# A change to a kernel

A Trainium2 kernel in raw Bass. Each change is traced through the code before it is run; then its result is given, and at the end why.

## The inputs

The reference program's inputs, by name, type and shape:

~~~text
x: float32 [1250, 512]
src: int32 [41250]
dst: int32 [41250]
edge_weight: float32 [41250]
L0_gnn_W1: float32 [512, 512]
L0_gnn_b1: float32 [512]
L0_gnn_W2: float32 [512, 512]
L0_gnn_b2: float32 [512]
L0_ffn_ln_scale: float32 [512]
L0_ffn_ln_bias: float32 [512]
L0_ffn_shared_in_w: float32 [2048, 512]
L0_ffn_shared_out_w: float32 [512, 1024]
L0_ffn_shared_out_b: float32 [512]
L0_ffn_expert_in_w: float32 [2048, 512]
L0_ffn_expert_out_weight: float32 [8, 512, 1024]
L0_ffn_expert_out_bias: float32 [8, 512]
L0_ffn_group_gate_w: float32 [2, 512]
L0_ffn_expert_gate_w: float32 [8, 512]
L0_ffn_group_bias: float32 [2]
L0_ffn_expert_bias: float32 [8]
~~~

## The kernel

This version passes the check below. Parts that the changes do not touch are left out, as marked.

~~~python
import concourse.bass as bass
from concourse import mybir
from contextlib import ExitStack
NODES, DIM, EDGES = 1250, 512, 41250
PT = 125
NT = NODES // PT
CT = DIM // 128
CH = 128
NCH = 324
CG = NCH // 3
DW = 16
NWIN = -(-NODES // DW)
DPAD = NWIN * DW
SLO = NODES // 2
HW2 = 313
SLP = 2 * HW2
KEYS = 2 * DW
NQ = 4
AHEAD = 2
NB = 4
HID = 1024
NE = 8
WS = 64.0
HS = 16.0
LNEPS = 1e-5
def gnn_ffn_kernel(nc, io, out, debug=None):
    f32, i32, i16 = mybir.dt.float32, mybir.dt.int32, mybir.dt.int16
    bf16, f16 = mybir.dt.bfloat16, mybir.dt.float16
    ALU = mybir.AluOpType
    ACT = mybir.ActivationFunctionType
    AX = mybir.AxisListType
    ds = bass.ds
    ctx = ExitStack()
    with ctx:
        size_of = {f32: 4, i32: 4, i16: 2, bf16: 2, f16: 2}
        base = 16512
        class Region:
            def __init__(self, start, size):
                self.at, self.end, self.start = start, start + size, start
            def __call__(self, name, shape, dt):
                n = size_of[dt]
                for s in shape[1:]:
                    n *= s
                t = nc.alloc_sbuf_tensor_at(name, shape, dt, offset=self.at)
                self.at += -(-n // 32) * 32
                assert self.at <= self.end, (name, self.at - self.start, self.end - self.start)
                return t
        def region(size):
            nonlocal base
            r = Region(base, size)
            base += size
            return r
        keep = region(20480 + 8704+256)
        slots = region(NE * 16384)
        share = region(40960)
        stage = region(212832 - base + 16512)
        def pb(name, banks=1, dt=f32):
            n = 512 * banks if dt == f32 else 1024 * banks
            return ctx.enter_context(nc.psum_tensor(name, [128, n], dt))
        def sem(name):
            return ctx.enter_context(nc.semaphore(name))
        x_sb = keep("x_sb", [PT, NT, DIM], f32)
        identf = keep("identf", [128, 128], f32)
        ident = keep("ident", [128, 128], f16)
        onesf = keep("onesf", [CG, NWIN], f32)
        AT_h = nc.alloc_sbuf_tensor_at("AT_h", [PT, NT, 2, DPAD], f16, offset=slots.start)
        AT_l = nc.alloc_sbuf_tensor_at("AT_l", [PT, NT, 2, DPAD], f16, offset=slots.start + NT * 2 * DPAD * 2)
        slots.at += NT * 2 * DPAD * 2 * 2
        e_src = share("e_src", [CH, NCH], i32)
        e_dst = share("e_dst", [CH, NCH], i32)
        e_w = share("e_w", [CH, NCH], f32)
        dst_c = share("dst_c", [CG, 3, CH], i32)
        slo_f = share("slo_f", [CH, NCH], f32)
        key_f = share("key_f", [CH, NCH], f32)
        wq = share("wq", [CH, NCH, NQ], bf16)
        scr0 = share("scr0", [CH, NCH], f32)
        scr1 = share("scr1", [CH, NCH], f32)
        oh_src = share("oh_src", [CH, NB * SLP], bf16)
        oh_key = share("oh_key", [CH, NB * 128], bf16)
        iota_s = share("iota_s", [CH, SLP], i16)
        iota_k = share("iota_k", [CH, NWIN * KEYS], i16)
        R = [share(f"R{i}", [128, SLP], f32) for i in range(2)]
        T = [slots(f"T{i}", [PT, 5 * 2 * KEYS], f32) for i in range(2)]
        comb = slots("comb", [128, 2 * KEYS], f32)
        tri = slots("tri", [128, 128], f32)
        dmm = slots("dmm", [CG, 6], f32)
        diag = slots("diag", [CG, 6, CG], f32)
        c_up = share("c_up", [NWIN, NCH], f32)
        c_dn = share("c_dn", [NWIN, NCH], f32)
        hit = slots("hit", [NWIN, NCH], f32)
        hit2 = slots("hit2", [NWIN, NCH], f32)
        wlim = slots("wlim", [NWIN, 2], f32)
        rcol = slots("rcol", [NWIN, 4], f32)
        pmark = keep("pmark", [1, 1], f32)
        amark = keep("amark", [1, 2], f32)
        scr_mark = keep("scr_mark", [1, 4], f32)
        rng = keep("rng", [1, NWIN * 4], i32)
        g_share = Region(share.start, 40960)
        xs = g_share("xs", [PT, NT, 2, DIM], f16)
        aggT = g_share("aggT", [128, CT, 2, NODES], f16)
        W = [slots(f"W{i}", [128, CT, 2, DIM], f16) for i in range(2)]
        xt = [slots(f"xt{i}", [PT, DIM], f32) for i in range(2)]
        raw = [stage(f"raw{i}", [128, 1024], f32) for i in range(2)]
        f_share = Region(share.start, 40960)
        zf = f_share("zf", [PT, NT, DIM], f32)
# ... lines 106 to 108 left out
        f_slots = Region(slots.start, NE * 16384)
# ... lines 110 to 136 left out
        e4 = [keep(f"e4_{i}", [PT, NT, 4], f32) for i in range(4)]
        r1 = [keep(f"r1_{i}", [PT, NT], f32) for i in range(5)]
        i4 = keep("i4", [PT, 4], f32)
        psR = [pb(f"psR{i}", 2) for i in range(2)]
        psT = [pb(f"psT{i}") for i in range(2)]
        psX = [pb(f"psX{i}") for i in range(2)]
        s_edge = [sem(f"s_edge{i}") for i in range(4)]
        s_const = sem("s_const")
        s_pc = sem("s_pc")
        s_vc = sem("s_vc")
# ... lines 147 to 151 left out
        oh_ready = sem("oh_ready")
        oh_free = sem("oh_free")
        r_full = sem("r_full")
        r_copied = sem("r_copied")
        t_full = sem("t_full")
        t_copied = sem("t_copied")
        at_hi = sem("at_hi")
        at_ready = sem("at_ready")
        s_dbg = sem("s_dbg")
        s_x = sem("s_x")
        s_bias = sem("s_bias")
        s_small = sem("s_small")
# ... lines 164 to 200 left out
        SPANS = [(0, 500), (500, 500), (1000, 250)]
        P_W, P_IN, P_OUT, P_EXP = 0, 4, 20, 24
        block = ctx.enter_context(nc.Block())
        @block.sync
        def _(sp):
            sp.dma_start(e_dst[:, :], io["e_dst"]).then_inc(s_edge[0], 16)
            sp.dma_start(dst_c[:, :, :], io["dst_c"]).then_inc(s_edge[1], 16)
            sp.dma_start(e_src[:, :], io["e_src"]).then_inc(s_edge[2], 16)
            sp.dma_start(e_w[:, :], io["e_w"]).then_inc(s_edge[3], 16)
            sp.dma_start(x_sb[:, :, :], io["x"]).then_inc(s_x, 16)
            for dst_t, name in ((b_bc[0], "b1"), (b_bc[1], "b2"), (gb10, "gb10")):
                sp.dma_start(dst_t[:, :], io[name].partition_broadcast(PT)).then_inc(s_small, 16)
            sp.dma_start(lnw[:, :, :], io["lnw"]).then_inc(s_small, 16)
            sp.dma_start(gate_raw[:, :, :], io["gate"]).then_inc(s_small, 16)
            def piece(i, p, src):
                if not isinstance(p, int) or p >= 2:
                    sp.wait_ge(w_lo, p - 1)
                sp.dma_start(raw[i][:, :], src).then_inc(s_w[i], 16)
            for p in range(P_EXP):
                name, q = ("gw", p) if p < P_IN else ("inw", p - P_IN) if p < P_OUT else ("outw", p - P_OUT)
                piece(p % 2, p, io[name][q])
            sp.wait_ge(w_lo, P_OUT + 1)
            sp.dma_start(bias9[:, :], io["bias9"]).then_inc(s_bias, 16)
            with sp.Fori(0, NE) as e:
                for q in range(4):
                    piece(q % 2, e * 4 + (P_EXP + q), io["expw"][ds(e, 1), q].rearrange("o p n -> (o p) n"))
            sp.wait_ge(s_final, NT)
            sp.dma_start(out.rearrange("(t p) n -> p t n", p=PT), x_sb[:, :, :]).then_inc(s_out, 16)
            sp.wait_ge(s_out, 16)
            if debug is not None:
                sp.wait_ge(at_ready, AHEAD + NWIN)
                sp.dma_start(debug["AT"][0], AT_h[:, :, :, :]).then_inc(s_dbg, 16)
                sp.dma_start(debug["AT"][1], AT_l[:, :, :, :]).then_inc(s_dbg, 16)
                sp.wait_ge(s_dbg, 32)
                sp.wait_ge(s_rng, 1)
                sp.dma_start(debug["rng"].rearrange("a (w k) -> a w k", k=4)[:, :, 0:3], rng[:, :].rearrange("a (w k) -> a w k", k=4)[:, :, 0:3]).then_inc(s_dbg, 16)
                sp.wait_ge(s_dbg, 48)
        @block.gpsimd
        def _(pool):
            g = nc.gpsimd
            g.memset(identf[:, :], 0.0).then_inc(s_pc, 1)
            g.memset(comb[:, :], 0.0).then_inc(s_pc, 1)
            g.memset(tri[:, :], 1.0).then_inc(s_pc, 1)
            g.memset(onesf[:, :], 1.0).then_inc(s_const, 1)
            pool.wait_ge(s_pc, 1)
            g.affine_select(out=identf[:, :], in_=identf[:, :], compare_op=ALU.not_equal, fill=1.0, base=0,
                            pattern=[[-1, 128]], channel_multiplier=1).then_inc(s_const, 1)
            pool.wait_ge(s_pc, 3)
            g.affine_select(out=tri[:, :], in_=tri[:, :], compare_op=ALU.is_gt, fill=0.0, base=0,
                            pattern=[[1, 128]], channel_multiplier=-1).then_inc(s_const, 1)
            g.iota(c_up[:, :], [[1, NCH]], base=1, channel_multiplier=0,
                   allow_small_or_imprecise_dtypes=True).then_inc(s_const, 1)
            g.iota(c_dn[:, :], [[-1, NCH]], base=NCH, channel_multiplier=0,
                   allow_small_or_imprecise_dtypes=True).then_inc(s_const, 1)
            g.iota(wlim[:, :], [[DW - 1, 2]], base=0, channel_multiplier=DW,
                   allow_small_or_imprecise_dtypes=True).then_inc(s_const, 1)
            g.iota(iota_s[:, :], [[1, SLP]], base=0, channel_multiplier=0,
                   allow_small_or_imprecise_dtypes=True).then_inc(s_const, 1)
            g.iota(iota_k[:, :], [[1, NWIN * KEYS]], base=0, channel_multiplier=0,
                   allow_small_or_imprecise_dtypes=True).then_inc(s_const, 1)
            g.iota(i4[:, :], [[-1, 4]], base=4, channel_multiplier=0,
                   allow_small_or_imprecise_dtypes=True).then_inc(s_const, 1)
            pool.wait_ge(s_pc, 2)
            cv = comb[:, :].rearrange("p (s m d) -> p m s d", s=2, m=2)
            n = 3
            for q in range(NQ):
                for s in range(2):
                    v = cv[:, 1 if q == NQ - 1 else 0, s, :]
                    last = g.affine_select(out=v, in_=v, compare_op=ALU.not_equal, fill=1.0,
                                           base=-(q * KEYS + s * DW), pattern=[[-1, DW]], channel_multiplier=1)
                    n += 1
                    last.then_inc(s_pc, 1)
                    pool.wait_ge(s_pc, n)
            g.tensor_copy(ident[:, :], identf[:, :]).then_inc(s_const, 1)
            def split(i, w):
                pool.wait_ge(t_copied, AHEAD + w + 1)
                src = T[i][:, :].rearrange("p (j m d) -> p j m d", m=2, d=DW)
                hi = AT_h[:, :, :, ds(w * DW, DW)]
                lo = AT_l[:, :, :, ds(w * DW, DW)]
                g.tensor_copy(hi, src).then_inc(at_hi, 1)
                pool.wait_ge(at_hi, w + 1)
                g.tensor_tensor(lo, src, hi, ALU.subtract).then_inc(at_ready, 1)
            g.memset(pmark[:, :], 0.0).then_inc(at_ready, AHEAD)
            split(0, 0)
            with pool.Fori(0, (NWIN - 1) // 2) as i:
                split(1, 2 * i + 1)
                split(0, 2 * i + 2)
        @block.vector
        def _(dve):
            v = nc.vector
            steps = [0]
            def link(ins):
                ins.then_inc(s_vc, 1)
                steps[0] += 1
                dve.wait_ge(s_vc, steps[0])
            def split_lo(i, p, dst):
                dve.wait_ge(w_hi, p + 1)
                v.scalar_tensor_tensor(dst[1], raw[i][:, :].rearrange("p (a n) -> p a n", a=dst[1].shape[1]), WS,
                                       dst[0], ALU.mult, ALU.subtract).then_inc(w_lo, 1)
            def rsqrt(vin, n, calls=[0]):
                vin.then_inc(s_sqin, 1)
                calls[0] += 1
                dve.wait_ge(s_sqin, calls[0])
                dve.wait_ge(s_sqout, calls[0])
                link(v.reciprocal(rx[:, 0:n], rw[:, 0:n]))
                link(v.tensor_tensor(rw[:, 0:n], rx[:, 0:n], rx[:, 0:n], ALU.mult))
                link(v.tensor_tensor(rw[:, 0:n], rw[:, 0:n], rv[:, 0:n], ALU.mult))
                link(v.tensor_scalar(rw[:, 0:n], rw[:, 0:n], -0.5, 1.5, ALU.mult, ALU.add))
                link(v.tensor_tensor(rx[:, 0:n], rx[:, 0:n], rw[:, 0:n], ALU.mult))
            def row_stats(src):
                for t in range(NT):
                    last = v.bn_stats(st6[:, t, :], src[:, t, :])
                link(last)
                for t in range(NT):
                    last = v.bn_aggr(mv[:, t, :], st6[:, t, :])
                link(last)
                rsqrt(v.tensor_scalar(rv[:, 0:NT], mv[:, :, 1], LNEPS, None, ALU.add), NT)
            dve.wait_ge(s_edge[1], 16)
            v.tensor_reduce(dmm[:, 0:3], dst_c[:, :, :], AX.X, ALU.min).then_inc(s_vc, 1)
            link(v.tensor_reduce(dmm[:, 3:6], dst_c[:, :, :], AX.X, ALU.max))
            steps[0] += 1
            dve.wait_ge(s_vc, steps[0])
            dve.wait_ge(s_const, 2)
            for k in range(6):
                v.tensor_scalar(diag[:, k, :], identf[0:CG, 0:CG], dmm[:, k:k + 1], None, ALU.mult).then_inc(s_dmm, 1)
            dve.wait_ge(s_edge[2], 16)
            dve.wait_ge(s_edge[0], 16)
            dlow, srcf, shi = scr0, scr1, slo_f
            v.tensor_single_scalar(dlow[:, :].bitcast(i32), e_dst[:, :], DW - 1, op=ALU.bitwise_and).then_inc(s_vc, 1)
            steps[0] += 1
            link(v.tensor_copy(srcf[:, :], e_src[:, :]))
# ... lines 332 to 335 left out
            dve.wait_ge(s_bc, 2)
            dve.wait_ge(s_const, 6)
            link(v.tensor_scalar(hit[:, :], psX[1][0:NWIN, 0:NCH], wlim[:, 0:1], None, ALU.is_ge))
            link(v.scalar_tensor_tensor(hit[:, :], psX[0][0:NWIN, 0:NCH], wlim[:, 1:2], hit[:, :], ALU.is_le, ALU.mult))
            v.tensor_tensor(hit2[:, :], hit[:, :], c_dn[:, :], ALU.mult).then_inc(s_vc, 1)
            steps[0] += 1
            link(v.tensor_tensor(hit[:, :], hit[:, :], c_up[:, :], ALU.mult))
            v.tensor_reduce(rcol[:, 0:1], hit2[:, :], AX.X, ALU.max).then_inc(s_vc, 1)
            steps[0] += 1
            link(v.tensor_reduce(rcol[:, 1:2], hit[:, :], AX.X, ALU.max))
            link(v.tensor_scalar(rcol[:, 2:3], rcol[:, 0:1], -1.0, float(NCH), ALU.mult, ALU.add))
            link(v.tensor_scalar(rcol[:, 2:3], rcol[:, 2:3], float(NCH - 3), None, ALU.min))
            link(v.tensor_tensor(rcol[:, 3:4], rcol[:, 1:2], rcol[:, 2:3], ALU.subtract))
            v.tensor_scalar(rcol[:, 3:4], rcol[:, 3:4], 3.0, None, ALU.max).then_inc(s_rcol, 1)
            dve.wait_ge(s_edge[3], 16)
            link(v.memset(wq[:, :, NQ - 1], 1.0))
            link(v.tensor_copy(wq[:, :, 0], e_w[:, :]))
            link(v.tensor_tensor(scr0[:, :], e_w[:, :], wq[:, :, 0], ALU.subtract))
            link(v.tensor_copy(wq[:, :, 1], scr0[:, :]))
            link(v.tensor_tensor(scr0[:, :], scr0[:, :], wq[:, :, 1], ALU.subtract))
            link(v.tensor_copy(wq[:, :, 2], scr0[:, :]))
            dve.wait_ge(s_rrow, 1)
            v.tensor_copy(rng[0:1, :].rearrange("p (w k) -> p k w", k=4)[:, 0:3, :],
                          psX[0][0:1, 0:3 * NWIN].rearrange("p (k w) -> p k w", k=3)).then_inc(s_rng, 1)
            dve.wait_ge(s_rng, 1)
            for p in range(P_IN):
# ... lines 362 to 366 left out
                                        ALU.subtract))
            link(v.memset(ones16[:, :], 1.0))
            dve.wait_ge(s_const, 10)
            v.memset(scr1[:, 0:1], 0.0).then_inc(oh_free, NB)
            with dve.Fori(0, NWIN) as w:
                c0 = dve.value_load(rng[0:1, ds(4 * w, 1)], min_val=0, max_val=NCH - 3)
                cnt = dve.value_load(rng[0:1, ds(4 * w + 1, 1)], min_val=3, max_val=NCH)
                n0 = dve.value_load(rng[0:1, ds(4 * w + 2, 1)], min_val=0, max_val=NCH * NWIN)
                with dve.Fori(0, cnt) as k:
                    c = dve.snap(c0 + k).with_bounds(min_val=0, max_val=NCH - 1)
                    slot = dve.snap((n0 + k) % NB, min_val=0, max_val=NB - 1)
                    dve.wait_ge(oh_free, n0 + k + 1)
                    v.tensor_scalar(oh_src[:, ds(slot * SLP, SLP)], iota_s[:, :], slo_f[:, ds(c, 1)], None,
                                    ALU.is_equal)
                    v.scalar_tensor_tensor(
                        oh_key[:, ds(slot * 128, 128)].rearrange("p (q k) -> p q k", q=NQ),
                        iota_k[:, ds(w * KEYS, KEYS)].unsqueeze(1).to_broadcast([CH, NQ, KEYS]),
                        key_f[:, ds(c, 1)],
                        wq[:, ds(c, 1), :].rearrange("p o q -> p (o q)").unsqueeze(2).to_broadcast([CH, NQ, KEYS]),
                        ALU.is_equal, ALU.mult).then_inc(oh_ready, 1)
            dve.wait_ge(s_x, 16)
            row_stats(x_sb)
            link(v.tensor_copy(rs[:, :], rx[:, 0:NT]))
# ... lines 390 to 398 left out
            def rows_lo(i, t, n):
                dve.wait_ge(xs_hi, n + 1)
                v.tensor_tensor(xs[:, ds(t, 1), 1, :].rearrange("p o n -> p (o n)"), xt[i][:, :],
                                xs[:, ds(t, 1), 0, :].rearrange("p o n -> p (o n)"), ALU.subtract).then_inc(xs_lo, 1)
            for t in range(NT):
                if t >= 2:
# ... lines 405 to 434 left out
            def in_piece(p):
                k, q = divmod(p - P_IN, 8)
                c, half = divmod(q, 2)
                wh = inW[1 - k][:, c:c + 1, :, half * 1024:half * 1024 + 1024]
                return wh[:, :, 0, :], wh[:, :, 1, :]
# ... lines 440 to 457 left out
            def flat_lo(t):
                dve.wait_ge(fl_hi, t + 1)
                v.tensor_tensor(flatT[:, :, 1, t * PT:(t + 1) * PT], vt[t % 2][:, :].rearrange("p (c n) -> p c n", c=CT),
                                flatT[:, :, 0, t * PT:(t + 1) * PT], ALU.subtract).then_inc(fl_lo, 1)
# ... lines 462 to 478 left out
            def wide(a):
                return a[:, :].unsqueeze(2).to_broadcast([PT, NT, 4])
# ... lines 481 to 495 left out
            def top(best, onehot):
                link(v.tensor_reduce(best[:, :], pr[:, :, :], AX.X, ALU.max))
                link(v.tensor_tensor(cand[:, :, :], pr[:, :, :], wide(best), ALU.is_equal))
                link(v.tensor_tensor(cand[:, :, :], cand[:, :, :], i4b, ALU.mult))
                link(v.tensor_reduce(den[:, :], cand[:, :, :], AX.X, ALU.max))
                link(v.tensor_tensor(onehot, cand[:, :, :], wide(den), ALU.is_equal))
# ... lines 502 to 539 left out
            def out_piece(slot, q):
                wh = outW[slot][:, 2 * q:2 * q + 2, :, :]
                return wh[:, :, 0, :], wh[:, :, 1, :]
# ... lines 543 to 554 left out
            def expert_tile(i, e, t, n):
                dve.wait_ge(out_full, 2 * NT + n + 1)
                dve.wait_ge(out_read, 2 * NT + n)
                xv = x_sb[:, ds(t, 1), :].rearrange("p o n -> p (o n)")
                return v.scalar_tensor_tensor(xv, psX[i][0:PT, :], comb8[:, ds(t, 1), ds(e, 1)].rearrange("p o n -> p (o n)"),
                                              xv, ALU.mult, ALU.add)
# ... lines 561 to 575 left out
        def _(pe):
            t = nc.tensor
            pe.wait_ge(s_dmm, 6)
            pe.wait_ge(s_const, 2)
            for k in range(6):
                last = t.matmul(psX[k // 3][0:NWIN, (k % 3) * CG:(k % 3 + 1) * CG], onesf[0:CG, 0:NWIN],
                                diag[:, k, :], start=True, stop=True)
                if k % 3 == 2:
                    last.then_inc(s_bc, 1)
            pe.wait_ge(s_rcol, 1)
            pe.wait_ge(s_const, 3)
            t.matmul(psX[0][0:1, 0:NWIN], rcol[:, 2:3], identf[0:NWIN, 0:NWIN], start=True, stop=True)
            t.matmul(psX[0][0:1, NWIN:2 * NWIN], rcol[:, 3:4], identf[0:NWIN, 0:NWIN], start=True, stop=True)
            t.matmul(psX[0][0:1, 2 * NWIN:3 * NWIN], rcol[:, 3:4], tri[0:NWIN, 0:NWIN], start=True,
                     stop=True).then_inc(s_rrow, 1)
            pe.wait_ge(s_rng, 1)
            pe.wait_ge(s_const, 10)
            def window(i, w):
                pe.wait_ge(r_copied, w + 1)
                cnt = pe.value_load(rng[0:1, ds(4 * w + 1, 1)], min_val=3, max_val=NCH)
                n0 = pe.value_load(rng[0:1, ds(4 * w + 2, 1)], min_val=0, max_val=NCH * NWIN)
                def step(k, start, stop):
                    slot = pe.snap((n0 + k) % NB, min_val=0, max_val=NB - 1)
                    pe.wait_ge(oh_ready, n0 + k + 1)
                    for h in range(2):
                        last = t.matmul(psR[i][:, h * 512:h * 512 + HW2], oh_key[:, ds(slot * 128, 128)],
                                        oh_src[:, ds(slot * SLP + h * HW2, HW2)], start=start, stop=stop)
                    last.then_inc(oh_free, 1)
                    return last
                step(0, True, False)
                with pe.Fori(1, cnt - 1) as k:
                    step(k, False, False)
                step(cnt - 1, False, True)
                t.matmul(psX[1][:, 0:1], ident[:, :], ident[:, 0:1], start=True, stop=True).then_inc(r_full, 1)
            def combine(i, w):
                pe.wait_ge(r_copied, AHEAD + w + 1)
                pe.wait_ge(t_copied, w + 1)
                for j in range(5):
                    last = t.matmul(psT[i][0:PT, j * 64:j * 64 + 64], R[i][:, j * PT:(j + 1) * PT], comb[:, :],
                                    start=True, stop=True)
                last.then_inc(t_full, 1)
            t.matmul(psX[1][:, 0:1], ident[:, :], ident[:, 0:1], start=True, stop=True).then_inc(t_full, AHEAD)
            window(0, 0)
            with pe.Fori(0, (NWIN - 1) // 2) as i:
                window(1, 2 * i + 1)
                combine(0, 2 * i)
                window(0, 2 * i + 2)
                combine(1, 2 * i + 1)
            combine(0, NWIN - 1)
            pe.wait_ge(at_ready, AHEAD + NWIN)
            with pe.Fori(0, NT) as j:
                for m in range(2):
                    for k in range(2 * NT):
                        A = (AT_h, AT_l)[k % 2]
                        last = t.matmul(psX[0][0:PT, ds(j + m * NT, 1)], A[:, k // 2, m, ds(j * PT, PT)],
                                        ones16[:, :], start=(k == 0), stop=(k == 2 * NT - 1))
            t.matmul(psX[1][:, 0:1], ident[:, :], ident[:, 0:1], start=True, stop=True).then_inc(s_deg, 1)
            def aggregate(layer):
                pe.wait_ge(xs_lo, (layer + 1) * NT)
# ... lines 635 to 745 left out
        def _(act):
            a = nc.scalar
            def split_hi(i, p, dst):
                act.wait_ge(s_w[i], (p // 2 + 1) * 16)
                a.activation(dst, raw[i][:, :].rearrange("p (a n) -> p a n", a=dst.shape[1]), ACT.Copy,
                             scale=WS).then_inc(w_hi, 1)
            for p in range(P_IN):
                split_hi(p % 2, p, W[p // 2][:, 2 * (p % 2):2 * (p % 2) + 2, 0, :])
            def evac_r(i, w):
                act.wait_ge(r_full, w + 1)
                act.wait_ge(t_full, w + 1)
                a.activation(R[i][:, :].rearrange("p (h s) -> p h s", h=2),
                             psR[i][:, :].rearrange("p (h s) -> p h s", h=2)[:, :, 0:HW2],
                             ACT.Copy).then_inc(r_copied, 1)
            def evac_t(i, w):
                act.wait_ge(t_full, AHEAD + w + 1)
                act.wait_ge(at_ready, w + 1)
                a.activation(T[i][:, :], psT[i][0:PT, 0:320], ACT.Copy).then_inc(t_copied, 1)
            act.wait_ge(s_const, 10)
            a.activation(amark[:, 0:1], ident[0:1, 0:1], ACT.Copy).then_inc(t_copied, AHEAD)
            a.activation(amark[:, 1:2], ident[0:1, 0:1], ACT.Copy).then_inc(r_copied, AHEAD)
            evac_r(0, 0)
            with act.Fori(0, (NWIN - 1) // 2) as i:
                evac_r(1, 2 * i + 1)
                evac_t(0, 2 * i)
                evac_r(0, 2 * i + 2)
                evac_t(1, 2 * i + 1)
            evac_t(0, NWIN - 1)
            def sqrt(n, calls):
                act.wait_ge(s_sqin, calls)
                a.activation(rw[:, 0:n], rv[:, 0:n], ACT.Sqrt).then_inc(s_sqout, 1)
            def rows_hi(layer):
                for t in range(NT):
                    act.wait_ge(xt_ready, layer * NT + t + 1)
                    a.activation(xs[:, t, 0, :], xt[t % 2][:, :], ACT.Copy).then_inc(xs_hi, 1)
            def agg_high(layer):
                for c in range(CT):
                    ps = agg_ps[c % 2]
                    act.wait_ge(agg_full, layer * CT + c + 1)
                    a.activation(aggT[:, c, 0, 0:1000].rearrange("p (a n) -> p a n", a=2),
                                 ps[0][:, :].rearrange("p (a n) -> p a n", a=2)[:, :, 0:500], ACT.Copy)
                    a.activation(aggT[:, c, 0, 1000:NODES], ps[1][:, 0:250], ACT.Copy).then_inc(agg_hi, 1)
            sqrt(NT, 1)
            sqrt(2 * NT, 2)
# ... lines 790 to 825 left out
            with act.Fori(0, NE // 2 - 1) as ep:
                for u in range(2):
                    act.wait_ge(out_full, ep * (2 * NT) + (2 * NT + (u + 1) * NT))
                    for q in range(4):
                        act.wait_ge(s_w[q % 2], ep * 64 + ((P_EXP + 8 + 4 * u + q) // 2 + 1) * 16)
                        a.activation(outW[1 + u][:, 2 * q:2 * q + 2, 0, :], raw[q % 2][:, :].rearrange("p (a n) -> p a n", a=2),
                                     ACT.Copy, scale=WS).then_inc(w_hi, 1)
_OUT_ROWS = NODES
DEBUG = False
def kernel(**inputs):
# ... lines 836 to 840 left out
    arrays, io = {}, {}
    def give(name, a):
        a = np.ascontiguousarray(a)
        arrays[f"in_{name}"] = a
        io[name] = nc.dram_tensor(f"in_{name}", a.shape, _mybir.dt.from_np(a.dtype), kind="ExternalInput").ap()
    def padded(a, fill):
        return np.concatenate([a, np.full(NCH * CH - EDGES, fill, a.dtype)])
    src, dst = padded(inputs["src"], 4000), padded(inputs["dst"], 2 * NODES)
    give("e_src", src.reshape(NCH, CH).T)
    give("e_dst", dst.reshape(NCH, CH).T)
    give("e_w", padded(inputs["edge_weight"], 0).reshape(NCH, CH).T)
    give("dst_c", dst.reshape(3, CG, CH).transpose(1, 0, 2))
    give("x", inputs["x"].reshape(NT, PT, DIM).transpose(1, 0, 2))
    give("b1", inputs["L0_gnn_b1"])
    give("b2", inputs["L0_gnn_b2"])
# ... lines 856 to 867 left out
    out = nc.dram_tensor("out_0_dram", (_OUT_ROWS, DIM), _mybir.dt.float32, kind="ExternalOutput").ap()
    dbg = None
    if DEBUG:
        at = nc.dram_tensor("dbg_AT", (2, PT, NT, 2, DPAD), _mybir.dt.float16, kind="ExternalOutput").ap()
        rg = nc.dram_tensor("dbg_rng", (1, NWIN * 4), _mybir.dt.int32, kind="ExternalOutput").ap()
# ... lines 873 to 877 left out
~~~

## The check

Each version is built for the chip and then run in the instruction-level simulator with its race detector on. The run must end, and the outputs must be finite and agree with the reference within bounds. A version can fail by a data race, a semaphore race, a deadlock, NaN or inf, wrong values, a read of memory that it has not written, or a refusal by the build. The simulator fills memory that was never written with NaN and refuses most reads of bytes that still belong to an earlier tile. The race detector takes semaphore waits and drains, with what follows from them, as order. Queue order serves between TensorE's matmuls and transposes, except in the row-tile case below; on another engine it does not order a compute instruction's write after an earlier compute instruction's read, whatever the distance. It also counts as data races, when nothing orders them, two engines on one PSUM bank and 32-partition quadrant, reads included; two matmuls from different row tiles of one tiling mode into one bank and quadrant; and two Pool instructions in which different Q7 cores both read or both write the same 16 partitions, the cores being counted from each operand's start partition. A wait on an engine's compute instruction covers its earlier compute instructions. Most reads of SBUF or PSUM bytes last written under another tensor's name are refused, padding included.

## Change 1, to the kernel above

~~~diff
--- before.py
+++ after.py
@@ -8,15 +8,20 @@
 CH = 128
 NCH = 324
 CG = NCH // 3
+GC = 3
+NG = NCH // GC
+NCP = NCH + GC
 DW = 16
 NWIN = -(-NODES // DW)
-DPAD = NWIN * DW
+DPAD = 1272
 SLO = NODES // 2
 HW2 = 313
 SLP = 2 * HW2
 KEYS = 2 * DW
 NQ = 4
 AHEAD = 2
+NOH = 9
+NKR = 3
 NB = 4
 HID = 1024
 NE = 8
@@ -50,7 +55,7 @@
             r = Region(base, size)
             base += size
             return r
-        keep = region(20480 + 8704+256)
+        keep = region(20480 + 8704 + 896)
         slots = region(NE * 16384)
         share = region(40960)
         stage = region(212832 - base + 16512)
@@ -66,40 +71,56 @@
         AT_h = nc.alloc_sbuf_tensor_at("AT_h", [PT, NT, 2, DPAD], f16, offset=slots.start)
         AT_l = nc.alloc_sbuf_tensor_at("AT_l", [PT, NT, 2, DPAD], f16, offset=slots.start + NT * 2 * DPAD * 2)
         slots.at += NT * 2 * DPAD * 2 * 2
-        e_src = share("e_src", [CH, NCH], i32)
-        e_dst = share("e_dst", [CH, NCH], i32)
-        e_w = share("e_w", [CH, NCH], f32)
-        dst_c = share("dst_c", [CG, 3, CH], i32)
-        slo_f = share("slo_f", [CH, NCH], f32)
-        key_f = share("key_f", [CH, NCH], f32)
-        wq = share("wq", [CH, NCH, NQ], bf16)
-        scr0 = share("scr0", [CH, NCH], f32)
-        scr1 = share("scr1", [CH, NCH], f32)
-        oh_src = share("oh_src", [CH, NB * SLP], bf16)
-        oh_key = share("oh_key", [CH, NB * 128], bf16)
+        prep = Region(share.at, 13000)
+        e_src = prep("e_src", [CH, NCP], i32)
+        e_dst = prep("e_dst", [CH, NCP], i32)
+        e_w = prep("e_w", [CH, NCP], f32)
+        scr0 = prep("scr0", [CH, NCP], f32)
+        scr1 = prep("scr1", [CH, NCP], f32)
+        c_up = prep("c_up", [NWIN, NCH], f32)
+        c_dn = prep("c_dn", [NWIN, NCH], f32)
+        oh_src = share("oh_src", [CH, NOH * SLP], bf16)
+        share.at = max(share.at, prep.at)
+        oh_key = share("oh_key", [CH, NKR * 4 * 128], bf16)
+        eq = share("eq", [CH, NKR, 4, KEYS], bf16)
+        key_g = share("key_g", [CH, NG, 4], f32)
+        slo_f = share("slo_f", [CH, NCP], f32)
+        key_f = share("key_f", [CH, NCP], f32)
+        wq = share("wq", [CH, NCP, NQ], bf16)
         iota_s = share("iota_s", [CH, SLP], i16)
         iota_k = share("iota_k", [CH, NWIN * KEYS], i16)
         R = [share(f"R{i}", [128, SLP], f32) for i in range(2)]
+        prep3 = Region(slots.at, 2560)
+        step_d = prep3("step_d", [CG, 3, CH], f32)
+        ends_f = prep3("ends_f", [1, 2, NG], f32)
         T = [slots(f"T{i}", [PT, 5 * 2 * KEYS], f32) for i in range(2)]
         comb = slots("comb", [128, 2 * KEYS], f32)
         tri = slots("tri", [128, 128], f32)
         dmm = slots("dmm", [CG, 6], f32)
+        dst_c = slots("dst_c", [CG, 3, CH + 1], i32)
+        viol = slots("viol", [CG, 2], f32)
+        vrow = slots("vrow", [1, 4], f32)
+        ones1 = slots("ones1", [1, 128], f32)
         diag = slots("diag", [CG, 6, CG], f32)
-        c_up = share("c_up", [NWIN, NCH], f32)
-        c_dn = share("c_dn", [NWIN, NCH], f32)
-        hit = slots("hit", [NWIN, NCH], f32)
-        hit2 = slots("hit2", [NWIN, NCH], f32)
+        prep2 = Region(slots.at, 4096)
+        hit = prep2("hit", [NWIN, NCH], f32)
+        hit2 = prep2("hit2", [NWIN, NCH], f32)
+        ends_i = prep2("ends_i", [1, 2, NG], i32)
+        base_f = prep2("base_f", [1, NG + 1], f32)
+        xt = [slots(f"xt{i}", [PT, DIM], f32) for i in range(2)]
         wlim = slots("wlim", [NWIN, 2], f32)
         rcol = slots("rcol", [NWIN, 4], f32)
+        marks = keep("marks", [1, 8], f32)
         pmark = keep("pmark", [1, 1], f32)
         amark = keep("amark", [1, 2], f32)
+        base_i = keep("base_i", [1, NG + 4], i32)
+        flag_i = keep("flag_i", [1, 1], i32)
         scr_mark = keep("scr_mark", [1, 4], f32)
         rng = keep("rng", [1, NWIN * 4], i32)
         g_share = Region(share.start, 40960)
         xs = g_share("xs", [PT, NT, 2, DIM], f16)
         aggT = g_share("aggT", [128, CT, 2, NODES], f16)
         W = [slots(f"W{i}", [128, CT, 2, DIM], f16) for i in range(2)]
-        xt = [slots(f"xt{i}", [PT, DIM], f32) for i in range(2)]
         raw = [stage(f"raw{i}", [128, 1024], f32) for i in range(2)]
         f_share = Region(share.start, 40960)
         zf = f_share("zf", [PT, NT, DIM], f32)
@@ -137,10 +158,11 @@
         e4 = [keep(f"e4_{i}", [PT, NT, 4], f32) for i in range(4)]
         r1 = [keep(f"r1_{i}", [PT, NT], f32) for i in range(5)]
         i4 = keep("i4", [PT, 4], f32)
+        print("SPACE", keep.end - keep.at, slots.end - slots.at, f_slots.end - f_slots.at, share.end-share.at, stage.end - stage.at)
         psR = [pb(f"psR{i}", 2) for i in range(2)]
         psT = [pb(f"psT{i}") for i in range(2)]
         psX = [pb(f"psX{i}") for i in range(2)]
-        s_edge = [sem(f"s_edge{i}") for i in range(4)]
+        s_edge = [sem(f"s_edge{i}") for i in range(5)]
         s_const = sem("s_const")
         s_pc = sem("s_pc")
         s_vc = sem("s_vc")
@@ -157,6 +179,20 @@
         t_copied = sem("t_copied")
         at_hi = sem("at_hi")
         at_ready = sem("at_ready")
+        s_viol = sem("s_viol")
+        g_start = sem("g_start")
+        s_base = sem("s_base")
+        s_bb = sem("s_bb")
+        s_flag = sem("s_flag")
+        g_oh = sem("g_oh")
+        g_eq = sem("g_eq")
+        g_q = sem("g_q")
+        g_sum = sem("g_sum")
+        g_rc = sem("g_rc")
+        g_comb = sem("g_comb")
+        g_hi = sem("g_hi")
+        g_lo = sem("g_lo")
+        g_zero = sem("g_zero")
         s_dbg = sem("s_dbg")
         s_x = sem("s_x")
         s_bias = sem("s_bias")
@@ -205,6 +241,7 @@
         def _(sp):
             sp.dma_start(e_dst[:, :], io["e_dst"]).then_inc(s_edge[0], 16)
             sp.dma_start(dst_c[:, :, :], io["dst_c"]).then_inc(s_edge[1], 16)
+            sp.dma_start(ends_i[:, :, :], io["ends"]).then_inc(s_edge[4], 16)
             sp.dma_start(e_src[:, :], io["e_src"]).then_inc(s_edge[2], 16)
             sp.dma_start(e_w[:, :], io["e_w"]).then_inc(s_edge[3], 16)
             sp.dma_start(x_sb[:, :, :], io["x"]).then_inc(s_x, 16)
@@ -272,19 +309,35 @@
                     last.then_inc(s_pc, 1)
                     pool.wait_ge(s_pc, n)
             g.tensor_copy(ident[:, :], identf[:, :]).then_inc(s_const, 1)
-            def split(i, w):
-                pool.wait_ge(t_copied, AHEAD + w + 1)
-                src = T[i][:, :].rearrange("p (j m d) -> p j m d", m=2, d=DW)
-                hi = AT_h[:, :, :, ds(w * DW, DW)]
-                lo = AT_l[:, :, :, ds(w * DW, DW)]
-                g.tensor_copy(hi, src).then_inc(at_hi, 1)
-                pool.wait_ge(at_hi, w + 1)
-                g.tensor_tensor(lo, src, hi, ALU.subtract).then_inc(at_ready, 1)
-            g.memset(pmark[:, :], 0.0).then_inc(at_ready, AHEAD)
-            split(0, 0)
-            with pool.Fori(0, (NWIN - 1) // 2) as i:
-                split(1, 2 * i + 1)
-                split(0, 2 * i + 2)
+            pool.wait_ge(s_flag, 1)
+            fast = pool.value_load(flag_i[0:1, 0:1])
+            with pool.If(fast > 0):
+                g.memset(AT_l[:, :, 1, :], 0.0).then_inc(g_zero, 1)
+                def keys(u, n):
+                    slot = u % NKR
+                    pool.wait_ge(g_eq, n + 1)
+                    pool.wait_ge(g_sum, n + 1)
+                    g.tensor_tensor(oh_key[:, slot * 512:(slot + 1) * 512].rearrange("p (c q k) -> p c q k", c=4, q=NQ),
+                                    eq[:, slot].unsqueeze(2).to_broadcast([CH, 4, NQ, KEYS]),
+                                    wq[:, ds(n * GC, 4), :].unsqueeze(3).to_broadcast([CH, 4, NQ, KEYS]),
+                                    ALU.mult).then_inc(g_q, 1)
+                with pool.Fori(0, NG // 6) as i:
+                    for u in range(6):
+                        keys(u, i * 6 + u)
+            with pool.Else():
+                def split(i, w):
+                    pool.wait_ge(t_copied, AHEAD + w + 1)
+                    src = T[i][:, :].rearrange("p (j m d) -> p j m d", m=2, d=DW)
+                    hi = AT_h[:, :, :, ds(w * DW, DW)]
+                    lo = AT_l[:, :, :, ds(w * DW, DW)]
+                    g.tensor_copy(hi, src).then_inc(at_hi, 1)
+                    pool.wait_ge(at_hi, w + 1)
+                    g.tensor_tensor(lo, src, hi, ALU.subtract).then_inc(at_ready, 1)
+                g.memset(pmark[:, :], 0.0).then_inc(at_ready, AHEAD)
+                split(0, 0)
+                with pool.Fori(0, (NWIN - 1) // 2) as i:
+                    split(1, 2 * i + 1)
+                    split(0, 2 * i + 2)
         @block.vector
         def _(dve):
             v = nc.vector
@@ -316,13 +369,28 @@
                 link(last)
                 rsqrt(v.tensor_scalar(rv[:, 0:NT], mv[:, :, 1], LNEPS, None, ALU.add), NT)
             dve.wait_ge(s_edge[1], 16)
-            v.tensor_reduce(dmm[:, 0:3], dst_c[:, :, :], AX.X, ALU.min).then_inc(s_vc, 1)
-            link(v.tensor_reduce(dmm[:, 3:6], dst_c[:, :, :], AX.X, ALU.max))
+            v.tensor_reduce(dmm[:, 0:3], dst_c[:, :, 0:CH], AX.X, ALU.min).then_inc(s_vc, 1)
+            link(v.tensor_reduce(dmm[:, 3:6], dst_c[:, :, 0:CH], AX.X, ALU.max))
             steps[0] += 1
             dve.wait_ge(s_vc, steps[0])
             dve.wait_ge(s_const, 2)
             for k in range(6):
                 v.tensor_scalar(diag[:, k, :], identf[0:CG, 0:CG], dmm[:, k:k + 1], None, ALU.mult).then_inc(s_dmm, 1)
+            link(v.tensor_tensor(step_d[:, :, :], dst_c[:, :, 1:CH + 1], dst_c[:, :, 0:CH], ALU.subtract))
+            link(v.tensor_reduce(viol[:, 0:1], step_d[:, :, :], AX.XY, ALU.min))
+            v.tensor_scalar(viol[:, 1:2], viol[:, 0:1], 0.0, None, ALU.is_lt).then_inc(s_viol, 1)
+            dve.wait_ge(s_edge[4], 16)
+            link(v.tensor_copy(ends_f[:, :, :], ends_i[:, :, :]))
+            link(v.memset(base_f[:, 0:1], 0.0))
+            link(v.memset(base_f[:, NG:NG + 1], float(NODES)))
+            link(v.tensor_scalar(base_f[:, 1:NG], ends_f[:, 0, 0:NG - 1], 1.0, None, ALU.add))
+            link(v.memset(ones1[:, :], 1.0))
+            v.tensor_copy(base_i[0:1, 0:NG], base_f[:, 0:NG]).then_inc(s_base, 1)
+            link(v.tensor_tensor(ends_f[:, 1, 0:NG - 1], ends_f[:, 0, 0:NG - 1], ends_f[:, 1, 0:NG - 1], ALU.is_ge))
+            link(v.tensor_tensor(ends_f[:, 0, :], base_f[:, 1:NG + 1], base_f[:, 0:NG], ALU.subtract))
+            link(v.tensor_reduce(vrow[:, 0:1], ends_f[:, 0, :], AX.X, ALU.max))
+            link(v.tensor_reduce(vrow[:, 1:2], ends_f[:, 1, 0:NG - 1], AX.X, ALU.max))
+            link(v.scalar_tensor_tensor(vrow[:, 2:3], vrow[:, 0:1], float(DW), vrow[:, 1:2], ALU.is_gt, ALU.add))
             dve.wait_ge(s_edge[2], 16)
             dve.wait_ge(s_edge[0], 16)
             dlow, srcf, shi = scr0, scr1, slo_f
@@ -354,6 +422,27 @@
             link(v.tensor_copy(wq[:, :, 1], scr0[:, :]))
             link(v.tensor_tensor(scr0[:, :], scr0[:, :], wq[:, :, 1], ALU.subtract))
             link(v.tensor_copy(wq[:, :, 2], scr0[:, :]))
+            dve.wait_ge(s_bb, 1)
+            bb = psX[1][:, 0:NG]
+            for part in range(2):
+                if part == 0:
+                    def cut(a):
+                        return a[:, 0:NCH].rearrange("p (g k) -> p g k", k=GC)
+                    kk, n = key_g[:, :, 0:GC], GC
+                else:
+                    def cut(a):
+                        return a[:, GC:NCP].rearrange("p (g k) -> p g k", k=GC)[:, :, 0:1]
+                    kk, n = key_g[:, :, GC:GC + 1], 1
+                rel = scr0[:, 0:NG * n].rearrange("p (g k) -> p g k", k=n)
+                fit = scr1[:, 0:NG * n].rearrange("p (g k) -> p g k", k=n)
+                link(v.tensor_tensor(rel, cut(e_dst), bb.unsqueeze(2).to_broadcast([CH, NG, n]), ALU.subtract))
+                link(v.tensor_scalar(fit, rel, 0.0, None, ALU.is_ge))
+                link(v.scalar_tensor_tensor(fit, rel, float(DW), fit, ALU.is_lt, ALU.mult))
+                link(v.tensor_scalar(kk, cut(e_src), float(SLO), float(DW), ALU.is_ge, ALU.mult))
+                link(v.tensor_tensor(kk, kk, rel, ALU.add))
+                link(v.scalar_tensor_tensor(kk, kk, 1.0, fit, ALU.add, ALU.mult))
+            link(v.tensor_tensor(vrow[:, 3:4], psX[1][0:1, 500:501], vrow[:, 2:3], ALU.add))
+            link(v.tensor_scalar(flag_i[:, :], vrow[:, 3:4], 0.5, None, ALU.is_lt))
             dve.wait_ge(s_rrow, 1)
             v.tensor_copy(rng[0:1, :].rearrange("p (w k) -> p k w", k=4)[:, 0:3, :],
                           psX[0][0:1, 0:3 * NWIN].rearrange("p (k w) -> p k w", k=3)).then_inc(s_rng, 1)
@@ -367,23 +456,65 @@
                                         ALU.subtract))
             link(v.memset(ones16[:, :], 1.0))
             dve.wait_ge(s_const, 10)
-            v.memset(scr1[:, 0:1], 0.0).then_inc(oh_free, NB)
-            with dve.Fori(0, NWIN) as w:
-                c0 = dve.value_load(rng[0:1, ds(4 * w, 1)], min_val=0, max_val=NCH - 3)
-                cnt = dve.value_load(rng[0:1, ds(4 * w + 1, 1)], min_val=3, max_val=NCH)
-                n0 = dve.value_load(rng[0:1, ds(4 * w + 2, 1)], min_val=0, max_val=NCH * NWIN)
-                with dve.Fori(0, cnt) as k:
-                    c = dve.snap(c0 + k).with_bounds(min_val=0, max_val=NCH - 1)
-                    slot = dve.snap((n0 + k) % NB, min_val=0, max_val=NB - 1)
-                    dve.wait_ge(oh_free, n0 + k + 1)
-                    v.tensor_scalar(oh_src[:, ds(slot * SLP, SLP)], iota_s[:, :], slo_f[:, ds(c, 1)], None,
-                                    ALU.is_equal)
-                    v.scalar_tensor_tensor(
-                        oh_key[:, ds(slot * 128, 128)].rearrange("p (q k) -> p q k", q=NQ),
-                        iota_k[:, ds(w * KEYS, KEYS)].unsqueeze(1).to_broadcast([CH, NQ, KEYS]),
-                        key_f[:, ds(c, 1)],
-                        wq[:, ds(c, 1), :].rearrange("p o q -> p (o q)").unsqueeze(2).to_broadcast([CH, NQ, KEYS]),
-                        ALU.is_equal, ALU.mult).then_inc(oh_ready, 1)
+            v.memset(marks[:, 6:7], 0.0).then_inc(oh_free, NB)
+            v.memset(marks[:, 0:1], 0.0).then_inc(g_lo, AHEAD)
+            v.memset(marks[:, 1:2], 0.0).then_inc(g_q, NKR)
+            v.memset(marks[:, 2:3], 0.0).then_inc(g_sum, NKR)
+            v.memset(marks[:, 3:4], 0.0).then_inc(g_rc, AHEAD)
+            v.memset(marks[:, 4:5], 0.0).then_inc(g_hi, 1)
+            v.memset(marks[:, 5:6], 0.0).then_inc(g_start, 1)
+            v.memset(marks[:, 7:8], 0.0).then_inc(s_flag, 1)
+            fast = dve.value_load(flag_i[0:1, 0:1])
+            def source(slot, c):
+                v.tensor_scalar(oh_src[:, slot * SLP:(slot + 1) * SLP], iota_s[:, :], slo_f[:, ds(c, 1)], None,
+                                ALU.is_equal).then_inc(g_oh, 1)
+            def group(u, n):
+                dve.wait_ge(g_sum, n + 2)
+                for k in range(1, GC + 1):
+                    source((u * GC + k) % NOH, n * GC + k)
+                dve.wait_ge(g_q, n + 1)
+                v.tensor_tensor(eq[:, u % NKR], iota_k[:, 1:KEYS + 1].unsqueeze(1).to_broadcast([CH, 4, KEYS]),
+                                key_g[:, ds(n, 1), :].rearrange("p o c -> p (o c)").unsqueeze(2).to_broadcast(
+                                    [CH, 4, KEYS]), ALU.is_equal).then_inc(g_eq, 1)
+            def low(i, n, b):
+                dve.wait_ge(g_hi, n + 2)
+                dve.wait_ge(g_lo, n + AHEAD)
+                v.tensor_tensor(AT_l[:, :, 0, ds(b, DW)],
+                                psT[i][0:PT, 0:320].rearrange("p (j m d) -> p m j d", m=2, d=DW)[:, 0],
+                                AT_h[:, :, 0, ds(b, DW)], ALU.subtract).then_inc(g_lo, 1)
+            def base(eng, n):
+                return eng.value_load(base_i[0:1, ds(n, 1)]).with_bounds(min_val=0, max_val=NODES)
+            with dve.If(fast > 0):
+                dve.wait_ge(g_start, 1)
+                source(0, 0)
+                for n in range(3):
+                    group(n, n)
+                with dve.Fori(0, (NG - 6) // 6) as i:
+                    for u in range(6):
+                        group(u + 3, i * 6 + (u + 3))
+                        low(u % 2, i * 6 + u, base(dve, i * 6 + u))
+                for n in range(NG - 3, NG):
+                    group(n, n)
+                    low((n - 3) % 2, n - 3, base(dve, n - 3))
+                for n in range(NG - 3, NG):
+                    low(n % 2, n, base(dve, n))
+            with dve.Else():
+                with dve.Fori(0, NWIN) as w:
+                    c0 = dve.value_load(rng[0:1, ds(4 * w, 1)], min_val=0, max_val=NCH - 3)
+                    cnt = dve.value_load(rng[0:1, ds(4 * w + 1, 1)], min_val=3, max_val=NCH)
+                    n0 = dve.value_load(rng[0:1, ds(4 * w + 2, 1)], min_val=0, max_val=NCH * NWIN)
+                    with dve.Fori(0, cnt) as k:
+                        c = dve.snap(c0 + k).with_bounds(min_val=0, max_val=NCH - 1)
+                        slot = dve.snap((n0 + k) % NB, min_val=0, max_val=NB - 1)
+                        dve.wait_ge(oh_free, n0 + k + 1)
+                        v.tensor_scalar(oh_src[:, ds(slot * SLP, SLP)], iota_s[:, :], slo_f[:, ds(c, 1)], None,
+                                        ALU.is_equal)
+                        v.scalar_tensor_tensor(
+                            oh_key[:, ds(slot * 128, 128)].rearrange("p (q k) -> p q k", q=NQ),
+                            iota_k[:, ds(w * KEYS, KEYS)].unsqueeze(1).to_broadcast([CH, NQ, KEYS]),
+                            key_f[:, ds(c, 1)],
+                            wq[:, ds(c, 1), :].rearrange("p o q -> p (o q)").unsqueeze(2).to_broadcast([CH, NQ, KEYS]),
+                            ALU.is_equal, ALU.mult).then_inc(oh_ready, 1)
             dve.wait_ge(s_x, 16)
             row_stats(x_sb)
             link(v.tensor_copy(rs[:, :], rx[:, 0:NT]))
@@ -582,7 +713,11 @@
                                 diag[:, k, :], start=True, stop=True)
                 if k % 3 == 2:
                     last.then_inc(s_bc, 1)
+            pe.wait_ge(s_viol, 1)
             pe.wait_ge(s_rcol, 1)
+            pe.wait_ge(s_base, 1)
+            t.matmul(psX[1][0:1, 500:501], viol[:, 1:2], onesf[0:CG, 0:1], start=True, stop=True)
+            t.matmul(psX[1][:, 0:NG], ones1[:, :], base_f[:, 0:NG], start=True, stop=True).then_inc(s_bb, 1)
             pe.wait_ge(s_const, 3)
             t.matmul(psX[0][0:1, 0:NWIN], rcol[:, 2:3], identf[0:NWIN, 0:NWIN], start=True, stop=True)
             t.matmul(psX[0][0:1, NWIN:2 * NWIN], rcol[:, 3:4], identf[0:NWIN, 0:NWIN], start=True, stop=True)
@@ -614,15 +749,49 @@
                     last = t.matmul(psT[i][0:PT, j * 64:j * 64 + 64], R[i][:, j * PT:(j + 1) * PT], comb[:, :],
                                     start=True, stop=True)
                 last.then_inc(t_full, 1)
-            t.matmul(psX[1][:, 0:1], ident[:, :], ident[:, 0:1], start=True, stop=True).then_inc(t_full, AHEAD)
-            window(0, 0)
-            with pe.Fori(0, (NWIN - 1) // 2) as i:
-                window(1, 2 * i + 1)
-                combine(0, 2 * i)
-                window(0, 2 * i + 2)
-                combine(1, 2 * i + 1)
-            combine(0, NWIN - 1)
-            pe.wait_ge(at_ready, AHEAD + NWIN)
+            pe.wait_ge(s_flag, 1)
+            fast = pe.value_load(flag_i[0:1, 0:1])
+            def sums(u, n):
+                pe.wait_ge(g_oh, n * GC + (GC + 1))
+                pe.wait_ge(g_q, n + (NKR + 1))
+                pe.wait_ge(g_rc, n + 1)
+                for k in range(GC + 1):
+                    c = (u * GC + k) % NOH
+                    for h in range(2):
+                        last = t.matmul(psR[u % 2][:, h * 512:h * 512 + HW2],
+                                        oh_key[:, (u % NKR) * 512 + k * 128:(u % NKR) * 512 + (k + 1) * 128],
+                                        oh_src[:, c * SLP + h * HW2:c * SLP + (h + 1) * HW2], start=(k == 0),
+                                        stop=(k == GC))
+                last.then_inc(g_sum, 1)
+            def parts(i, n):
+                pe.wait_ge(g_rc, n + (AHEAD + 1))
+                pe.wait_ge(g_lo, n + 1)
+                for j in range(5):
+                    last = t.matmul(psT[i][0:PT, j * 64:j * 64 + 64], R[i][:, j * PT:(j + 1) * PT], comb[:, :],
+                                    start=True, stop=True)
+                last.then_inc(g_comb, 1)
+            with pe.If(fast > 0):
+                sums(0, 0)
+                with pe.Fori(0, (NG - 6) // 6) as i:
+                    for u in range(6):
+                        sums(u + 1, i * 6 + (u + 1))
+                        parts(u % 2, i * 6 + u)
+                for n in range(NG - 6, NG - 1):
+                    sums(n + 1, n + 1)
+                    parts(n % 2, n)
+                parts(1, NG - 1)
+                pe.wait_ge(g_lo, AHEAD + NG)
+                pe.wait_ge(g_zero, 1)
+            with pe.Else():
+                t.matmul(psX[1][:, 0:1], ident[:, :], ident[:, 0:1], start=True, stop=True).then_inc(t_full, AHEAD)
+                window(0, 0)
+                with pe.Fori(0, (NWIN - 1) // 2) as i:
+                    window(1, 2 * i + 1)
+                    combine(0, 2 * i)
+                    window(0, 2 * i + 2)
+                    combine(1, 2 * i + 1)
+                combine(0, NWIN - 1)
+                pe.wait_ge(at_ready, AHEAD + NWIN)
             with pe.Fori(0, NT) as j:
                 for m in range(2):
                     for k in range(2 * NT):
@@ -761,16 +930,41 @@
                 act.wait_ge(t_full, AHEAD + w + 1)
                 act.wait_ge(at_ready, w + 1)
                 a.activation(T[i][:, :], psT[i][0:PT, 0:320], ACT.Copy).then_inc(t_copied, 1)
-            act.wait_ge(s_const, 10)
-            a.activation(amark[:, 0:1], ident[0:1, 0:1], ACT.Copy).then_inc(t_copied, AHEAD)
-            a.activation(amark[:, 1:2], ident[0:1, 0:1], ACT.Copy).then_inc(r_copied, AHEAD)
-            evac_r(0, 0)
-            with act.Fori(0, (NWIN - 1) // 2) as i:
-                evac_r(1, 2 * i + 1)
-                evac_t(0, 2 * i)
-                evac_r(0, 2 * i + 2)
-                evac_t(1, 2 * i + 1)
-            evac_t(0, NWIN - 1)
+            act.wait_ge(s_flag, 1)
+            fast = act.value_load(flag_i[0:1, 0:1])
+            def copy_sums(i, n):
+                act.wait_ge(g_sum, n + (NKR + 1))
+                a.activation(R[i][:, :].rearrange("p (h s) -> p h s", h=2),
+                             psR[i][:, :].rearrange("p (h s) -> p h s", h=2)[:, :, 0:HW2],
+                             ACT.Copy).then_inc(g_rc, 1)
+            def high(i, n, b):
+                act.wait_ge(g_comb, n + 1)
+                act.wait_ge(g_lo, n + AHEAD)
+                a.activation(AT_h[:, :, :, ds(b, DW)], psT[i][0:PT, 0:320].rearrange("p (j m d) -> p j m d", m=2, d=DW),
+                             ACT.Copy).then_inc(g_hi, 1)
+            def act_base(n):
+                return act.value_load(base_i[0:1, ds(n, 1)]).with_bounds(min_val=0, max_val=NODES)
+            with act.If(fast > 0):
+                copy_sums(0, 0)
+                with act.Fori(0, (NG - 6) // 6) as i:
+                    for u in range(6):
+                        copy_sums((u + 1) % 2, i * 6 + (u + 1))
+                        high(u % 2, i * 6 + u, act_base(i * 6 + u))
+                for n in range(NG - 6, NG - 1):
+                    copy_sums((n + 1) % 2, n + 1)
+                    high(n % 2, n, act_base(n))
+                high(1, NG - 1, act_base(NG - 1))
+            with act.Else():
+                act.wait_ge(s_const, 10)
+                a.activation(amark[:, 0:1], ident[0:1, 0:1], ACT.Copy).then_inc(t_copied, AHEAD)
+                a.activation(amark[:, 1:2], ident[0:1, 0:1], ACT.Copy).then_inc(r_copied, AHEAD)
+                evac_r(0, 0)
+                with act.Fori(0, (NWIN - 1) // 2) as i:
+                    evac_r(1, 2 * i + 1)
+                    evac_t(0, 2 * i)
+                    evac_r(0, 2 * i + 2)
+                    evac_t(1, 2 * i + 1)
+                evac_t(0, NWIN - 1)
             def sqrt(n, calls):
                 act.wait_ge(s_sqin, calls)
                 a.activation(rw[:, 0:n], rv[:, 0:n], ACT.Sqrt).then_inc(s_sqout, 1)
@@ -844,12 +1038,15 @@
         arrays[f"in_{name}"] = a
         io[name] = nc.dram_tensor(f"in_{name}", a.shape, _mybir.dt.from_np(a.dtype), kind="ExternalInput").ap()
     def padded(a, fill):
-        return np.concatenate([a, np.full(NCH * CH - EDGES, fill, a.dtype)])
+        return np.concatenate([a, np.full(NCP * CH - EDGES, fill, a.dtype)])
     src, dst = padded(inputs["src"], 4000), padded(inputs["dst"], 2 * NODES)
-    give("e_src", src.reshape(NCH, CH).T)
-    give("e_dst", dst.reshape(NCH, CH).T)
-    give("e_w", padded(inputs["edge_weight"], 0).reshape(NCH, CH).T)
-    give("dst_c", dst.reshape(3, CG, CH).transpose(1, 0, 2))
+    give("e_src", src.reshape(NCP, CH).T)
+    give("e_dst", dst.reshape(NCP, CH).T)
+    give("e_w", padded(inputs["edge_weight"], 0).reshape(NCP, CH).T)
+    by_chunk = np.concatenate([dst.reshape(NCP, CH)[:NCH], dst.reshape(NCP, CH)[1:NCH + 1, :1]], axis=1)
+    give("dst_c", by_chunk.reshape(3, CG, CH + 1).transpose(1, 0, 2))
+    by_group = dst.reshape(NCP // GC, GC, CH)
+    give("ends", np.stack([by_group[:NG, GC - 1, CH - 1], by_group[1:NG + 1, 0, CH - 1]])[None])
     give("x", inputs["x"].reshape(NT, PT, DIM).transpose(1, 0, 2))
     give("b1", inputs["L0_gnn_b1"])
     give("b2", inputs["L0_gnn_b2"])
~~~

### Trace

1. The diff, in order.
 - Constants: GC=3, NG=108, NCP=327, DPAD 1264→1272, NOH=9, NKR=3. `keep` grows 640 bytes, so `stage` shrinks 640.
 - SBUF: `prep` lies under `oh_src`, `prep3` under `T`, `prep2` under `xt`. New tiles: `eq`, `key_g`, `step_d`, `ends_f`, `viol`, `vrow`, `ones1`, `ends_i`, `base_f`, `marks`, `base_i`, `flag_i`.
 - Semaphores: `s_edge[4]`, `s_viol`, `s_base`, `s_bb`, `s_flag`, the `g_*` set.
 - SP: loads `ends_i`.
 - Pool, DVE, PE, ACT: If/Else on `flag_i`. The old loops sit in Else; the fast path runs 108 groups of four chunks.
 - DVE and PE prelude: group bases and keys, with psX[1] columns 0:108 and 500.
 - Host: padding to 327 chunks, `dst_c` with 129 columns, `ends`.

2. Space in `slots` (131072). AT 2×50880=101760; T 2560; comb 256, tri 512, dmm 32, dst_c 1568, viol 32, vrow 32, ones1 512, diag 2592 reach 109856; xt 4096 gives 113952; wlim and rcol 64 give 114016; W 16384 gives 130400. That fits with 672 to spare. `prep3` needs 1536+864=2400 of 2560. `prep2` needs 1312+1312+864+448=3936 of 4096, inside xt's 4096.

3. Space in `share`: prep 5×1312+2×1312=9184, below 13000 and below oh_src's 11296. Then 3072, 768, 1728, 1312, 1312, 2624, 1280, 5056, 5056 end at 33504 of 40960. `keep` gains 32+448+32=512 against 640. The rest of `stage` and the `f_slots` tiles are in left-out lines; their totals and overlays cannot be formed.

4. Overlays. Does `oh_src` overwrite live edge data? `source(0, 0)` follows `dve.wait_ge(g_start, 1)`, incremented by a late DVE memset, so every earlier DVE read of e_src, e_dst, e_w, scr0, scr1, c_up and c_dn is covered, and the loads and iotas were waited on before. Else-path writes wait on `oh_free`, from a late memset too. `ends_f` and `step_d` under T are finished before `s_flag`, for which ACT waits. `base_f` under xt is read by PE; DVE waits `s_bb` before going on. No stale name is read.

5. Prelude order. PE waits `s_viol`, `s_rcol`, `s_base`; DVE issues all three before waiting `s_bb`, so there is no cycle. `hit` reads of psX are over by `s_rcol`, so the new matmuls into psX[1] meet no reader. The second `start=True` clears bits but not data, as the Trainium skill's PSUM page states, so column 500 survives. DVE reads `bb` while PE writes only psX[0]; PE's next psX[1] write is past `s_flag`. Each key instruction has at most one PSUM input. The matmul shapes are [108,1]×[108,1] and [1,128]×[1,108]; both use rows from 0.

6. Values. Base[n]=end[n-1]+1, base[0]=0, base[108]=1250. Group 107 covers chunks 321..324; padding dst 2500 gives rel above 16, so fit=0 and key 0. Keys where fit=1 are 1..32 against `iota_k[:, 1:KEYS + 1]`, matching comb's s*16+d. Columns past end[n] hold partial sums, but is anything left so? Group n+1 starts exactly at end[n]+1 and rewrites them. The flag demands sorted dst, gaps at most 16, and end[n] below the last dst of chunk 3n+3, so a node's spill is within four chunks. AT's last column is at most 1250+15=1265, below 1272. Plane m=1 holds small counts, exact in f16, so `AT_l[:, :, 1, :]` zero is right, and PE waits `g_zero`.

7. `oh_src` ring. Chunk c uses slot c%9; the six-unrolled body shifts by 18 chunks, so slots agree. Group n's chunk 3n+3 replaces 3n-6, last read by sums(n-2). `g_sum` starts at 3, so sums(n-2) done is n+2: exactly the wait. n=0 needs 2, n=1 needs 3, both met by 3; n=2 needs 4, sums(0). `g_oh` after group n is 1+3(n+1)=3n+4, what PE awaits.

8. `eq` and `oh_key`. DVE waits `g_q` n+1: 3+(n-3)+1, keys(n-3) done. Pool waits `g_sum` n+1: sums(n-3) done. PE waits `g_q` n+4: keys(n) done. The Pool operands have three free dimensions (4,4,32), as the old split had, all in SBUF, starting at partition 0. wq index 321..324 is below 327. Seeds and later increments come from different engines: can they mix? All seeds precede the `s_flag` memset on DVE, for which the others wait, so the order is fixed.

9. psR and R. sums(n) waits `g_rc` n+1, seed 2 plus n-1 copies: copy n-2 done. copy_sums waits `g_sum` n+4: sums(n) done. R[n%2] was read by parts(n-2); ACT ran high(n-2) earlier with `g_comb` ≥ n-1, so the overwrite is ordered.

10. psT and AT. parts(n) waits `g_lo` n+1: low(n-2) done. high(n) waits `g_comb` n+1 and `g_lo` n+2: low(n-1) done, so the overlapping AT_h columns are not rewritten under a read. low(n) waits `g_hi` n+2: high(n) done, so ACT and DVE never read one psT bank together. Each low also waits for the one before.

11. Liveness. DVE: groups 0..2, then group(n+3), low(n). group(2) needs sums(0), group(3) needs sums(1), low(0) needs high(0), which follows copy 1 and parts(0). PE runs sums(1) before parts(0). A middle trip: group(53) needs sums(51), whose inputs are group 51, keys 51 and copy 49; all precede. Loops of 17×6 give groups 3..104, lows 0..101; tails give groups 105..107, lows 102..107. PE ends parts(1,107), `g_lo`=110, matched by `AHEAD + NG`. ACT's counts match PE's.

12. `value_load`: DVE reads flag_i after a linked write and base_i after linked successors; ACT reads both after `s_flag`. No `link` is inside a branch, so `steps` stays right. Left-out lines form slo_f and key_f; whether they cover all 327 columns is unseen, though the printed neighbours use whole tiles.

13. Weighing. No count or overlay in print fails. The riskiest new access is ACT rewriting AT_h columns that DVE reads in `low`; `act.wait_ge(g_lo, n + AHEAD)` closes it. Residual risk is in unseen `f_slots` overlays after W and xt moved, and in the `stage` total. The forecast is a pass.

Verdict before the run: it passes the check (chance of passing: 77 in 100).

### Result

The version passed the check.

## Why change 1 passed

A near version failed with a data race:

~~~text
RaceCondition: Single-core race (core 0)
WRITE(oh_src_62) without proper synchronization with prior op WRITE(scr1_59) which is DVE instruction #74, but this WRITE is only synchronized with DVE instructions through #73.
Prior Instruction I-592 : DVE Memset out=[dt.float32@scr1_59_set+1:[[327, 128], [1, 1]]] mode=Const constant=0  update:S[s_flag]++1
[cut]
~~~

From that version to this one:

~~~diff
--- before.py
+++ after.py
@@ -457,5 +457,5 @@
             link(v.memset(ones16[:, :], 1.0))
             dve.wait_ge(s_const, 10)
-            v.memset(scr1[:, 0:1], 0.0).then_inc(oh_free, NB)
+            v.memset(marks[:, 6:7], 0.0).then_inc(oh_free, NB)
             v.memset(marks[:, 0:1], 0.0).then_inc(g_lo, AHEAD)
             v.memset(marks[:, 1:2], 0.0).then_inc(g_q, NKR)
@@ -464,5 +464,5 @@
             v.memset(marks[:, 4:5], 0.0).then_inc(g_hi, 1)
             v.memset(marks[:, 5:6], 0.0).then_inc(g_start, 1)
-            v.memset(scr1[:, 1:2], 0.0).then_inc(s_flag, 1)
+            v.memset(marks[:, 7:8], 0.0).then_inc(s_flag, 1)
             fast = dve.value_load(flag_i[0:1, 0:1])
             def source(slot, c):
@@ -940,5 +940,5 @@
             def high(i, n, b):
                 act.wait_ge(g_comb, n + 1)
-                act.wait_ge(g_hi, n + 1)
+                act.wait_ge(g_lo, n + AHEAD)
                 a.activation(AT_h[:, :, :, ds(b, DW)], psT[i][0:PT, 0:320].rearrange("p (j m d) -> p j m d", m=2, d=DW),
                              ACT.Copy).then_inc(g_hi, 1)
~~~

`prep` starts where `oh_src` starts, so `scr1` lies under the one-hot ring. From the printed sizes, `scr1` begins 5248 bytes in, and slot 4 of `oh_src` spans 5008 to 6260. On the fast path, the first write there is chunk 4, in `group(1)`.

Before it, DVE has waited only on `g_start` and on early seeds of `g_sum` and `g_q`. These cover DVE's work up to the `g_start` memset. The `s_flag` memset comes one instruction later. In the near version that memset wrote `scr1[:, 1:2]`. The message names this pair: the `oh_src` write is ordered after DVE instructions through #73, and the memset is #74. The deciding rule: on an engine other than TensorE, an overlapping same-engine write needs a wait or an explicit drain that covers the earlier write.

Now `v.memset(marks[:, 7:8], 0.0).then_inc(s_flag, 1)` writes `marks`, in `keep`, which shares no bytes with the ring.

The second place is `high`. Its 16 columns can overlap those of the previous group, which `low` on DVE reads. The near version's `act.wait_ge(g_hi, n + 1)` covered only ACT's own earlier `high`. `act.wait_ge(g_lo, n + AHEAD)` is met only after `low(n-1)`: seed 2 plus n increments. The printed part of the message names only the first pair, so the run does not show this one.

On a chip. No chip run of this version is shown, and a pass in the simulator leaves that open.

The trace in hindsight. The forecast was right. Step 10 decided half of it: it recounted `g_lo` n+2 as `low(n-1)` done, which closes the AT_h overwrite. Step 4 closed the `share` overlay for the earlier edge-data accesses through `g_start`. It did not ask about the `s_flag` memset issued after that seed, nor note that `marks` in `keep` is what keeps that write off `oh_src`.

No step that carries the verdict is false. Step 8's remark that seeds and later increments come from different engines does not hold for `g_lo`, which DVE both seeds and increments; nothing rests on it.

The result settles for the simulator the open doubts of steps 3, 12 and 13: the unseen `f_slots` overlays, the `stage` total, and, as far as the fast branch reads it, the left-out lines forming `slo_f`. For these, step 12 leaned on neighbouring code. The near version's message shows that its run took the fast branch: only the nine-slot ring reaches `scr1`, while the four slots of the `Else` path end at byte 5008. The lines that form `flag_i` do not differ in the passing version.

To carry over. When a buffer is laid over scratch tiles, check every late marker write into those tiles, and confirm that the first overlapping write waits on something at or after the last marker. When output windows overlap between groups, check that the writer waits for the other engine's reader of the previous window.
